# A change to a kernel

A Trainium2 kernel in raw Bass. Each change is traced through the code before it is run; then its result is given, and at the end why.

## The inputs

From the reference program:

~~~python
kernel_name = 'mk_decoder_postln_d1_seqx_r2_e0f250'
~~~

The reference program's inputs, by name, type and shape:

~~~text
x: float32 [8, 512, 512]
ctx_1024: float32 [8, 512, 512]
L0_attn_decay_logit: float32 [512]
L0_attn_W: float32 [512, 512]
L0_attn_b: float32 [512]
L0_attn_conv_w: float32 [512, 1, 5]
L0_attn_conv_b: float32 [512]
L0_xattn_igate_w: float32 [8, 1536]
L0_xattn_igate_b: float32 [8]
L0_xattn_fgate_w: float32 [8, 1536]
L0_xattn_fgate_b: float32 [8]
L0_xattn_ln_scale: float32 [512]
L0_ffn_r1_w: float32 [256, 518]
L0_ffn_r1_b: float32 [256]
L0_ffn_r2_w: float32 [32, 256]
L0_ffn_w_up: float32 [32, 2048, 512]
L0_ffn_w_down: float32 [32, 512, 1024]
L0_ffn_a_up: float32 [16, 256, 512]
L0_ffn_a_down: float32 [16, 512, 128]
~~~

## The kernel

This version passes the check below. Parts that the changes do not touch are left out, as marked.

~~~python
from contextlib import ExitStack
import concourse.bass as bass
# ... lines 3 to 8 stand in the diff
ACT = mybir.ActivationFunctionType
AX = mybir.AxisListType
P = 128
NB, T, D = 8, 512, 512
C = D // P
TB = T // P
NT = NB * TB
TAPS, PAD = 5, 2
NH, DH = 8, 64
NE, NG = 32, 16
# ... lines 19 to 22 left out
CAP = int(1.25 * NB * T / NE)
CAP2 = CAP - P
NTOK = NB * T
NSTAT = 6
GATE = 40
GROW = 72
NP = NH // 2
VW = DH + 1
# ... lines 31 to 37 left out
class Batch:
    def __init__(self, t, off):
        self.t, self.off, self.slot = t, off, off % 2
# ... lines 41 to 47 left out
    def landed(self, dmas=1):
        fixed = 16 * dmas * (self.off // 2 + 1)
        return fixed if isinstance(self.t, int) else self.t * (8 * dmas) + fixed
class Steps:
    def __init__(self, sem, names, lead=0):
        self.sem, self.names, self.lead, self.next = sem, names, lead, 0
        self.index = {n: i for i, n in enumerate(names)}
    def __call__(self, name):
        assert self.names[self.next] == name, (name, self.names[self.next])
        self.next = (self.next + 1) % len(self.names)
        return self.sem
    def at(self, name, b):
        per = len(self.names)
        return self.sem, b.line(per, self.lead * per + self.index[name] + 1)
    def start(self, eng):
        if self.lead:
            eng.sem_inc(self.sem, self.lead * len(self.names))
class Room:
    def __init__(self, arena, size, used=0):
        self.arena, self.size, self.used = arena, size, used
    def take(self, *shape, dt=F32):
# ... lines 69 to 75 stand in the diff
        if dt != F32:
            v = v.bitcast(dt)
        if len(shape) == 2:
            v = v.rearrange("p (a b) -> p a b", a=shape[0])
        if len(shape) == 3:
            v = v.rearrange("p (a b c) -> p a b c", a=shape[0], b=shape[1])
        return v
def run_pipeline(step):
    for n in range(NB + 2):
        step(Batch(0, n), a=n < NB, s=1 <= n <= NB, r=n >= 2, x1=n + 1 < NB, x2=n + 2 < NB)
# ... lines 86 to 94 left out
def decoder_kernel(nc, xT_d, kT_d, v_d, decay_d, WT_d, b_d, cw_d, cb_d, wi_d, wf_d, ib_d, fb_d, ln_d,
                   r1x_d, r1s_d, r1b_d, r2_d, wup_d, wdn_d, aup_d, adn_d, out_d):
    x2_d = nc.dram_tensor("x2_rows", (NTOK + CAP, D), F32, kind="Internal").ap()
    acc_d = nc.dram_tensor("acc_rows", (NTOK + CAP, D), F32, kind="Internal").ap()
    x2_q, acc_q = (t.rearrange("n (g d) -> (n g) d", g=C) for t in (x2_d, acc_d))
    ctx = ExitStack()
    with ctx:
        def sem(name):
            return ctx.enter_context(nc.semaphore(name))
        every = {e: [] for e in ("tensor", "vector", "scalar", "pool")}
        def steps(name, names, lead=3):
            p = Steps(sem(name), names, lead)
            every[name.split("_")[-1]].append(p)
            return p
# ... lines 109 to 114 left out
        ROOM = 51520
        arena = ctx.enter_context(nc.sbuf_tensor("arena", [P, ROOM], F32))
# ... lines 117 to 121 left out
        ident = keep.take(P)
# ... lines 123 to 126 left out
        w_all = keep.take(NT, 2)
        e_all = keep.take(NT, 2)
        tid_l = keep.take(2 * NE)
        w_l = keep.take(2 * NE)
        quarter = keep.take(1)
        idx_l = keep.take(2 * NE, dt=I32)
        iota_e = keep.take(NE)
        idx_g = [keep.take(2, dt=I32) for _ in range(2)]
        idx_s = [keep.take(2, dt=I32) for _ in range(2)]
        room = Room(arena, ROOM)
# ... lines 137 to 157 left out
        xT = room.take(C, T + 2 * PAD)
        ST = room.take(C, T)
        cv = room.take(C, T)
        x1 = [room.take(TB, D) for _ in range(2)]
        qT = [room.take(C, T) for _ in range(2)]
        kT = [room.take(C, T) for _ in range(2)]
        qs = [room.take(INT) for _ in range(2)]
        va = [room.take(TB, NH * VW + PVN - VW) for _ in range(2)]
        Dm = [room.take(2 * T) for _ in range(2)]
        vw = room.take(TB - 1, NH, VW)
        St = room.take(TB - 1, NP, VW)
        x2 = [room.take(TB, D) for _ in range(2)]
        x2T = room.take(C, T)
        raw = x2T.rearrange("p c t -> p (c t)").rearrange("p (a d) -> p a d", a=TB)
        hg = room.take(RM, T)
        wgv = hg[:, 0, 0:C * 32].rearrange("p (c g) -> p c g", c=C)
# ... lines 174 to 179 stand in the diff
        Fr = [room.take(INT, dt=BF16) for _ in range(2)]
        Ff = g_rel.rearrange("p a t -> p (a t)")
        Fm = room.take(INT, dt=BF16)
        gm = room.take(T)
        bfs = [room.take(T, dt=BF16) for _ in range(2)]
        gcol = [room.take(TB, NH) for _ in range(2)]
        en = [room.take(TB, NH) for _ in range(2)]
# ... lines 187 to 209 left out
        pr = room.take(TB, NE)
# ... lines 211 to 213 left out
        oh0 = room.take(TB, NE)
        oh1 = room.take(TB, NE)
        wsum = room.take(TB)
        Wb = bank[0:2]
        Tb = bank[2]
        Bb = bank[3]
# ... lines 220 to 225 left out
        st_x2 = [sem(f"st_x2_{i}") for i in range(2)]
        st_acc = [sem(f"st_acc{i}") for i in range(2)]
# ... lines 228 to 243 left out
        ga_a = steps("gate_scalar", ["parts", "ig", "abs", "relu", "exp", "log", "hi", "m0", "mid", "F", "Fhi", "gcol", "en", "w", "Fm", "Fmid"])
        ga_v = steps("gate_vector", ["cum", "g", "max", "neg", "r1", "lo", "Fr", "Flo"])
# ... lines 246 to 262 left out
        ro_v = steps("router_vector", ["above", "cnt", "extr0", "extr1", "msq", "var", "stats",
                                       "lmax", "lsub"])
        so_v = steps("softmax_vector", ["lsum", "lrec", "prob", "top", "at",
                                       "sum2", "rec2", "oh", "ohs", "save"])
        ro_p = steps("router_pool", ["clamp", "std", "l2"])
        b0 = Batch(0, 0)
        bl = Batch(0, NB - 1)
        xc = xT[:, :, PAD:PAD + T]
        room2 = Room(arena, ROOM)
        wu = [room2.take(C, 2 * INTER) for _ in range(2)]
        wd = [room2.take(J, D) for _ in range(2)]
        au = [room2.take(C, 2 * AINT) for _ in range(2)]
        ad = [room2.take(D) for _ in range(2)]
        late = room2.used
        scT = room2.take(NT // 4, P)
        cmpb = room2.take(NT // 4, P)
        scH = room2.take(NT // 4 * P, dt=BF16)
# ... lines 280 to 307 stand in the diff
        sg = [room3.take(CAP) for _ in range(2)]
        hact = room3.take(J + 1, CAP)
        yy = [room3.take(D + P) for _ in range(2)]
        room4 = Room(arena, ROOM)
        fin = [room4.take(TB, D) for _ in range(NB)]
        ln_st = [room4.take(TB, 6) for _ in range(2)]
        ln_mv = [room4.take(TB, 2) for _ in range(2)]
        ln_rs = [room4.take(TB) for _ in range(2)]
# ... lines 316 to 321 left out
        ld_ad = [sem(f"ld_adown{i}") for i in range(2)]
        ld_g = [sem(f"gathered{i}") for i in range(2)]
        st_y = sem("scattered")
        NSEL = MAXBIT + 1
# ... lines 326 to 340 stand in the diff
        up_v = steps("up_vector", [f"mul{j}" for j in range(J + 1)], 2)
        xr_t = steps("rowsin_tensor", ["x0", "x1"], 2)
        xr_a = steps("rowsin_scalar", ["x0", "x1"], 2)
        yr_t = steps("rowsout_tensor", ["y0", "y1"], 2)
# ... lines 345 to 347 left out
        ld_f = [sem(f"ld_fin{i}") for i in range(NB)]
# ... lines 349 to 355 left out
        def _(sp):
            for done in st_x2 + st_acc:
                sp.sem_inc(done, 16)
            def load_x(b):
                sp.wait_ge(*re_v.at(f"tap{TAPS - 2}_{C - 1}", b - 1))
# ... lines 361 to 367 left out
            def store_x2(b):
                sp.wait_ge(*n3_a.at(f"out{TB - 1}", b))
                for rows, done in ((x2_d, st_x2), (acc_d, st_acc)):
                    dst = rows[0:NTOK].rearrange("(n a p) d -> n p a d", a=TB, p=P)[b.line(1)]
                    sp.dma_start(dst, x2[b.slot]).then_inc(done[b.slot], 16)
# ... lines 373 to 379 left out
            for dst, src in ((a_dec, decay_d), (cw, cw_d), (cb, cb_d), (rb, b_d)):
                sp.dma_start(dst, src).then_inc(ld_first, 16)
# ... lines 382 to 384 left out
            for dst, src in ((wgq[:, :, 0:NH], wi_d[:, 0:C]), (wgk[:, :, 0:NH], wi_d[:, C:2 * C]),
# ... lines 386 to 389 left out
                sp.dma_start(dst, src).then_inc(ld_c, 16)
            for rows in (x2_d, acc_d):
                sp.dma_start(rows[NTOK:NTOK + P], zeros).then_inc(st_dum, 16)
                sp.dma_start(rows[NTOK + P:], zeros[0:CAP2]).then_inc(st_dum, 16)
# ... lines 394 to 396 left out
            sp.wait_ge(*so_v.at("save", bl))
            sp.wait_ge(*ro_t.at("lg", bl))
            for done in st_x2 + st_acc:
                sp.wait_ge(done, 16 * NB // 2 + 16)
# ... lines 401 to 416 left out
            for b in range(NB):
                src = acc_d[0:NTOK].rearrange("(n a p) d -> n p a d", a=TB, p=P)[b]
                sp.dma_start(fin[b], src).then_inc(ld_f[b], 16)
# ... lines 420 to 422 left out
            sp.wait_ge(st_f, 16 * NB)
        @block.tensor
        def _(pe):
            start(pe, "tensor")
            pe.wait_ge(ld_c, 16 * NCONST)
            pe.wait_ge(*cs_p.at("iota", b0))
            pe.wait_ge(*cs_v.at("gkv", b0))
            def broadcast_max(b, h):
                if h == 0:
                    pe.wait_ge(*ga_v.at("lo", b))
                    pe.wait_ge(*ga_a.at("mid", b))
# ... lines 434 to 439 left out
                pe.matmul(Bb[:, :], sel[:, h, :], bfs[b.slot], start=False, stop=True).then_inc(bc_t(f"bc{h}"), 1)
            def broadcast_decay(b, j):
# ... lines 442 to 445 left out
                pe.wait_ge(*ga_v.at("Flo", b))
                pe.wait_ge(*ga_a.at("Fmid", b))
                pe.matmul(Bb[:, 0:INT], selF[0:GROW, j, :], Fr[b.slot][0:GROW, :], start=True, stop=True)\
                    .then_inc(fb_t(f"f{j}"), 1)
            def retention(b, tb):
                pe.wait_ge(*re_v.at(f"tap{TAPS - 2}_{C - 1}", b))
# ... lines 452 to 458 left out
                rows = slice(tb * P, (tb + 1) * P)
# ... lines 460 to 487 left out
            def gates_sum(b):
                pe.wait_ge(*ga_a.at("parts", b))
                pe.matmul(Tb[0:GATE, :], gsum, gpart, start=True, stop=True).then_inc(ga_t("gates"), 1)
            def gate_columns(b):
                pe.wait_ge(*ga_v.at("neg", b))
# ... lines 493 to 497 left out
                m.then_inc(ga_t("cols"), 1)
            def state(b):
                pe.wait_ge(*ga_a.at("w", b))
                pe.wait_ge(*ga_v.at("Flo", b))
                pe.wait_ge(*ga_a.at("Fmid", b))
# ... lines 503 to 507 left out
                for q in range(TB - 1):
# ... lines 509 to 511 left out
                    for h in range(NH):
                        half = slice(h % 2 * DH, h % 2 * DH + DH)
# ... lines 514 to 516 left out
            def scores(b, j):
# ... lines 518 to 521 left out
                for tb in range(TB):
                    rows = slice(tb * P, (tb + 1) * P)
                    for r in range(2):
                        half = slice(r * DH, (r + 1) * DH)
# ... lines 526 to 528 left out
            def values(b, j):
# ... lines 530 to 546 left out
                for q in range(TB - 1):
                    for r in range(2):
                        half = slice(r * DH, (r + 1) * DH)
# ... lines 550 to 553 left out
            def router_in(b, before, tiles):
                for tb in tiles:
# ... lines 556 to 561 left out
                    else:
                        pe.wait_ge(*ro_a.at("lg", b - 1))
                        pe.wait_ge(*st_a.at("S0", bl))
                        pe.wait_ge(*st_v.at("S1", bl))
# ... lines 566 to 568 left out
            def router_stats(b, before):
                pe.wait_ge(*ro_v.at("stats", b))
                pe.wait_ge(*ro_p.at("l2", b))
                if before:
                    pe.wait_ge(*ga_a.at("relu", b + 2))
                else:
                    pe.wait_ge(*st_v.at("S2", bl))
# ... lines 576 to 661 left out
            pe.wait_ge(*so_v.at("save", bl))
            for half in range(2):
                for k in range(4):
                    m = pe.transpose(Wb[half][:, k * P:(k + 1) * P], sc_all[:, half * 4 + k, :], ident)
                m.then_inc(se_t(f"scT{half}"), 1)
# ... lines 667 to 675 stand in the diff
            pe.wait_ge(*se_v.at("masked", b0))
            for half in range(2):
                for k in range(4):
# ... lines 679 to 696 stand in the diff
                    pe.wait_ge(*xr_a.at(f"x{k}", e - 1))
                    for c in range(C * k, C + k):
                        at = c % C * P
                        m = pe.transpose(Xb[k][:, at:at + P], xg[e.slot][:, c * P:(c + 1) * P], ident)
                    m.then_inc(xr_t(f"x{k}"), 1)
            def up(e, j):
# ... lines 703 to 712 left out
                for g in range(2):
                    for c in range(C):
                        w = wu[e.slot][:, c, g * INTER + j * P:g * INTER + (j + 1) * P] if j < J else \
                            au[e.slot][:, c, g * AINT:(g + 1) * AINT]
                        m = pe.matmul(u[:, g * CAP:(g + 1) * CAP], w, xeT[:, c, :], start=(c == 0), stop=(c == C - 1))
# ... lines 718 to 742 left out
        def _(act):
# ... lines 744 to 755 left out
            def raw_rows(b, tb):
# ... lines 757 to 759 left out
                act.activation(raw[:, tb, :], Wb[tb % 2][:, :], ACT.Copy).then_inc(n1_a(f"raw{tb}"), 1)
# ... lines 761 to 787 left out
            def gates_0(b):
                act.wait_ge(*ga_t.at("parts", b))
                act.activation(gpart, Tb[:, :], ACT.Copy).then_inc(ga_a("parts"), 1)
            def gates_1(b):
                act.wait_ge(*ga_v.at("lo", b - 1))
                act.wait_ge(*ga_t.at("gates", b))
                act.activation(g_ig[0:NH], Tb[0:NH, :], ACT.Identity, bias=gbias[0:NH]).then_inc(ga_a("ig"), 1)
                act.activation(g_ab[0:NH], Tb[32:GATE, :], ACT.Abs, bias=gbias[32:GATE]).then_inc(ga_a("abs"), 1)
                act.activation(g_rl[0:NH], Tb[32:GATE, :], ACT.Relu, scale=-1.0, bias=nbias[32:GATE])\
                    .then_inc(ga_a("relu"), 1)
                act.wait_ge(*ga_a.at("abs", b))
                act.activation(g_ab[0:NH], g_ab[0:NH], ACT.Exp, scale=-1.0).then_inc(ga_a("exp"), 1)
                act.wait_ge(*ga_a.at("exp", b))
                act.activation(g_ab[0:NH], g_ab[0:NH], ACT.Ln, bias=1.0).then_inc(ga_a("log"), 1)
            def gates_3(b):
                act.wait_ge(*ga_v.at("max", b))
                act.wait_ge(*ga_v.at("Flo", b - 1))
                act.wait_ge(*bc_t.at(f"bc{NH - 1}", b - 2))
                act.activation(bfs[b.slot][0:NH], g_m[0:NH], ACT.Copy, scale=-1.0).then_inc(ga_a("hi"), 1)
            def gates_4(b):
                act.wait_ge(*ga_v.at("r1", b))
                act.activation(g_m0[0:NH], g_r[0:NH], ACT.Copy).then_inc(ga_a("m0"), 1)
                act.activation(bfs[b.slot][32:GATE], g_r[0:NH], ACT.Copy).then_inc(ga_a("mid"), 1)
            def gates_f(b):
                act.wait_ge(*ga_p.at("fromend", b))
                act.wait_ge(*fb_t.at(f"f{NP - 1}", b - 2))
                act.activation(Ff[0:NH], Ff[0:NH], ACT.Exp, scale=-1.0).then_inc(ga_a("F"), 1)
                act.wait_ge(*ga_a.at("F", b))
                act.activation(Fr[b.slot][0:NH], Ff[0:NH], ACT.Copy).then_inc(ga_a("Fhi"), 1)
            def gates_g(b):
                act.wait_ge(*ga_v.at("Fr", b))
                act.activation(Fm[0:NH], g_r[0:NH, 0:INT], ACT.Copy).then_inc(ga_a("Fm"), 1)
                act.activation(Fr[b.slot][32:GATE], g_r[0:NH, 0:INT], ACT.Copy).then_inc(ga_a("Fmid"), 1)
            def gates_5(b):
                act.wait_ge(*ga_t.at("cols", b))
# ... lines 823 to 825 left out
                cols = Tb[:, 0:TB * GROW].rearrange("p (a g) -> p a g", a=TB)
                act.activation(gcol[b.slot], cols[:, :, 0:NH], ACT.Copy).then_inc(ga_a("gcol"), 1)
                act.activation(en[b.slot], cols[:, :, 32:32 + NH], ACT.Exp).then_inc(ga_a("en"), 1)
                act.activation(wcol, cols[:, :, 64:64 + NH], ACT.Exp).then_inc(ga_a("w"), 1)
            def decays(b, h):
# ... lines 831 to 835 left out
                if h == 0:
                    act.wait_ge(*ga_a.at("gcol", b))
# ... lines 838 to 842 left out
            def first_state(b):
                act.wait_ge(*st_t.at("p0", b))
                act.activation(St[:, 0].rearrange("p j w -> p (j w)"), Wb[0][:, 0:SW], ACT.Copy).then_inc(st_a("S0"), 1)
# ... lines 846 to 854 left out
            def router_stats(b):
                act.wait_ge(*ro_t.at("st", b))
                act.activation(stT[0:NSTAT], Tb[0:NSTAT, :], ACT.Copy).then_inc(ro_a("st"), 1)
            def router_2(b, k):
                act.wait_ge(*ro_t.at("lg", b - 1))
                act.wait_ge(*ro_t.at(f"h{k}", b))
                act.activation(hg[:, k, :], Wb[k][:, :], ACT.Gelu, bias=r1b[:, k:k + 1]).then_inc(ro_a(f"h{k}"), 1)
# ... lines 862 to 866 left out
            def router_4(b):
                act.wait_ge(*ro_v.at("lsub", b))
                act.activation(pr, pr, ACT.Exp).then_inc(ro_a("exp"), 1)
# ... lines 870 to 943 left out
            def expert(e, first, last):
                for j in range(J + 1):
# ... lines 946 to 951 left out
                    act.activation(sg[k], Ub[k][:, 0:CAP], ACT.Silu).then_inc(up_a(f"silu{j}"), 1)
# ... lines 953 to 957 left out
        def _(dve):
# ... lines 959 to 977 left out
            def retained(b, c):
# ... lines 979 to 982 left out
                for i, k in enumerate(k for k in range(TAPS) if k != PAD):
                    if i:
                        dve.wait_ge(*re_v.at(f"tap{i - 1}_{c}", b))
                    dve.scalar_tensor_tensor(cv[:, c, :], xT[:, c, k:k + T], cw[:, c, k:k + 1], cv[:, c, :],
                                             ALU.mult, ALU.add).then_inc(re_v(f"tap{i}_{c}"), 1)
# ... lines 988 to 1003 left out
            def scale_queries(b, j):
# ... lines 1005 to 1009 left out
                dve.tensor_tensor(qs[j % 2], qT[b.slot][:, j, P:T], Bb[:, 0:INT], ALU.mult).then_inc(qs_v(f"qs{j}"), 1)
            def weigh_values(b):
                dve.wait_ge(*ga_a.at("w", b))
                dve.wait_ge(*st_t.at(f"p{TB - 2}", b - 1))
                dve.wait_ge(ld_v[b.slot], b.landed(TB))
                src = va[b.slot][:, 0:TB - 1, 0:NH * VW].rearrange("p a (h w) -> p a h w", h=NH)
                dve.tensor_tensor(vw, src, wcol[:, 0:TB - 1].unsqueeze(3).to_broadcast([P, TB - 1, NH, VW]), ALU.mult)\
                    .then_inc(st_v("vw"), 1)
            def later_states(b):
                for q in (1, 2):
# ... lines 1020 to 1029 left out
                    dve.tensor_tensor(St[:, q], St[:, q], new, ALU.add).then_inc(st_v(f"S{q}"), 1)
            def head_out(b, j):
                pv = Pp[:, :].rearrange("p (r t) -> p r t", r=2)[:, :, 0:TB * PVN].rearrange("p r (a w) -> p r a w", a=TB)
                dve.wait_ge(*pv_t.at(f"pv{j}", b))
                if j == 0:
                    dve.wait_ge(*ga_a.at("en", b))
# ... lines 1036 to 1038 left out
                    dve.wait_ge(st_x2[b.slot], b.landed())
                    dve.wait_ge(st_acc[b.slot], b.landed())
# ... lines 1041 to 1049 left out
                dve.tensor_scalar(den, den, CELL_EPS, None, ALU.add).then_inc(ev_v(f"eps{j}"), 1)
# ... lines 1051 to 1087 left out
            def gates_2(b):
                dve.wait_ge(*ga_a.at("log", b))
                dve.wait_ge(*ga_a.at("relu", b))
                dve.wait_ge(*ga_p.at("fromend", b - 1))
                dve.tensor_tensor_scan(g_cs[0:NH], g_rl[0:NH], g_ab[0:NH], 0.0, ALU.add, ALU.add).then_inc(ga_v("cum"), 1)
                dve.wait_ge(*ga_v.at("cum", b))
                dve.wait_ge(*ga_t.at("cols", b - 1))
                dve.tensor_tensor(gm[0:NH], g_ig[0:NH], g_cs[0:NH], ALU.add).then_inc(ga_v("g"), 1)
                dve.wait_ge(*ga_v.at("g", b))
                dve.tensor_tensor_scan(g_m[0:NH], gm[0:NH], gm[0:NH], -3.0e38, ALU.max, ALU.max).then_inc(ga_v("max"), 1)
                dve.wait_ge(*ga_v.at("max", b))
                dve.tensor_tensor(gm[32:GATE], g_cs[0:NH], g_m[0:NH], ALU.subtract).then_inc(ga_v("neg"), 1)
            def gates_3(b):
                dve.wait_ge(*ga_a.at("hi", b))
                dve.scalar_tensor_tensor(g_r[0:NH], g_m[0:NH], -1.0, bfs[b.slot][0:NH], ALU.mult, ALU.subtract)\
                    .then_inc(ga_v("r1"), 1)
            def gates_4(b):
                dve.wait_ge(*ga_a.at("m0", b))
                dve.tensor_tensor(bfs[b.slot][64:64 + NH], g_r[0:NH], g_m0[0:NH], ALU.subtract).then_inc(ga_v("lo"), 1)
            def gates_f(b):
                dve.wait_ge(*ga_a.at("Fhi", b))
                dve.wait_ge(*ga_a.at("mid", b))
                dve.wait_ge(*ga_v.at("lo", b))
                dve.tensor_tensor(g_r[0:NH, 0:INT], Ff[0:NH], Fr[b.slot][0:NH], ALU.subtract).then_inc(ga_v("Fr"), 1)
            def gates_g(b):
                dve.wait_ge(*ga_a.at("Fm", b))
                dve.tensor_tensor(Fr[b.slot][64:64 + NH], g_r[0:NH, 0:INT], Fm[0:NH], ALU.subtract).then_inc(ga_v("Flo"), 1)
            def router_sparse(b, part):
# ... lines 1116 to 1127 left out
                m.then_inc(ro_v("cnt"), 1)
            def router_extreme(b, k):
# ... lines 1130 to 1132 left out
                dve.tensor_reduce(st6[:, :, 2 + k], x2[b.slot], AX.X, (ALU.min, ALU.max)[k]).then_inc(ro_v(f"extr{k}"), 1)
            def router_stats(b):
# ... lines 1135 to 1139 left out
                dve.scalar_tensor_tensor(rvar, rsq, 1.0 / (D - 1.0), rt, ALU.mult, ALU.subtract).then_inc(ro_v("var"), 1)
                dve.tensor_scalar(st6[:, :, 0], rsum, 1.0 / D, None, ALU.mult)
                dve.wait_ge(*ro_v.at("cnt", b))
                dve.tensor_scalar(st6[:, :, 5], nz, 1.0 / D, None, ALU.mult).then_inc(ro_v("stats"), 1)
            def softmax_1(b):
                dve.wait_ge(*ro_a.at("lg", b))
                dve.wait_ge(*so_v.at("save", b - 1))
                dve.tensor_reduce(nmx, lg, AX.X, ALU.max).then_inc(ro_v("lmax"), 1)
# ... lines 1148 to 1150 left out
            def softmax_2(b):
                dve.wait_ge(*ro_a.at("exp", b))
                dve.tensor_reduce(wsum, pr, AX.X, ALU.add).then_inc(so_v("lsum"), 1)
# ... lines 1154 to 1159 left out
            def top_two(b):
# ... lines 1161 to 1167 left out
                dve.tensor_tensor(wsum, top8[:, :, 0], top8[:, :, 1], ALU.add).then_inc(so_v("sum2"), 1)
# ... lines 1169 to 1172 left out
                io = iota_e.unsqueeze(1).to_broadcast([P, TB, NE])
# ... lines 1174 to 1176 left out
                dve.tensor_tensor(tiles_of(w_all, b), top8[:, :, 0:2], wsum.unsqueeze(2).to_broadcast([P, TB, 2]),
                                  ALU.mult).then_inc(so_v("oh"), 1)
                dve.wait_ge(*so_v.at("oh", b))
                dve.tensor_tensor(oh0, oh0, oh1, ALU.add).then_inc(so_v("ohs"), 1)
# ... lines 1181 to 1186 left out
            def step(n, a, s, r, x1, x2):
# ... lines 1188 to 1249 left out
                if n.off == NB + 1:
                    softmax_2(n - 2)
                    top_two(n - 2)
            for c in range(C):
                retained(b0, c)
                if c == 0:
                    dve.wait_ge(ld_c, 16 * NCONST)
                    dve.tensor_scalar(nbias[32:GATE], gbias[32:GATE], -1.0, None, ALU.mult)
                    dve.tensor_tensor(wgk, wgk, wgv, ALU.add).then_inc(cs_v("gkv"), 1)
# ... lines 1259 to 1264 stand in the diff
                    .then_inc(se_v(f"scT{half}"), 1)
            for c in range(C):
                dve.memset(quarter[CAP2 * c:CAP2 * (c + 1)], float(c))
            dve.memset(thr, 1 << MAXBIT).then_inc(se_v("thr"), 1)
            dve.wait_ge(*se_v.at("scT1", b0))
            upper = scT.rearrange("p a b -> p (a b)").bitcast(BF16).rearrange("p (n k) -> p n k", k=2)[:, :, 1]
# ... lines 1271 to 1279 stand in the diff
                dve.wait_ge(*se_v.at(f"bit{i}", b0))
                below = 1 << (MAXBIT - i - 1) if i < NSEL - 1 else 0
                dve.scalar_tensor_tensor(thr, bit, below, thr, ALU.bitwise_xor, ALU.bitwise_xor)\
                    .then_inc(se_v(f"thr{i}"), 1)
                dve.wait_ge(*se_v.at(f"thr{i}", b0))
            dve.tensor_scalar(gt, scT, thf, None, ALU.is_gt, ALU.add, accum_out=cnt).then_inc(se_v("gt"), 1)
            dve.wait_ge(*se_t.at("gtc", b0))
            dve.tensor_scalar(need, Tb[:, 0:1], -1.0, float(CAP), ALU.mult, ALU.add).then_inc(se_v("need"), 1)
            dve.tensor_scalar(off, thf, 0.0, 2.0, ALU.is_equal, ALU.mult).then_inc(se_v("off"), 1)
            dve.wait_ge(*se_v.at("off", b0))
            dve.tensor_tensor(off, off, thf, ALU.add).then_inc(se_v("eqthr"), 1)
            dve.wait_ge(*se_v.at("eqthr", b0))
            dve.tensor_scalar(eq, scT, off, None, ALU.is_equal).then_inc(se_v("eq"), 1)
            dve.wait_ge(*se_v.at("eq", b0))
            def flat(ap):
                return ap.rearrange("p a b -> p (a b)")
            one_row = ones.to_broadcast([P, NT // 4 * P])
            dve.tensor_tensor_scan(flat(cmpb), one_row, flat(eq), 0.0, ALU.mult, ALU.add).then_inc(se_v("eqscan"), 1)
            dve.wait_ge(*se_t.at("eqo", b0))
            dve.tensor_copy(base, Tb[:, 0:1]).then_inc(se_v("eqoff"), 1)
            dve.wait_ge(*se_v.at("eqoff", b0))
            dve.tensor_scalar(cmpb, cmpb, base, need, ALU.add, ALU.is_le).then_inc(se_v("eqok"), 1)
            dve.wait_ge(*se_v.at("eqok", b0))
            dve.tensor_tensor(cmpb, cmpb, eq, ALU.mult).then_inc(se_v("eqsel"), 1)
            dve.wait_ge(*se_v.at("eqsel", b0))
            dve.tensor_tensor(gt, gt, cmpb, ALU.add).then_inc(se_v("sel"), 1)
            dve.wait_ge(*se_v.at("sel", b0))
            dve.tensor_tensor_scan(flat(pos), one_row, flat(gt), 0.0, ALU.mult, ALU.add).then_inc(se_v("scan"), 1)
            dve.wait_ge(*se_t.at("selo", b0))
            dve.tensor_copy(base, Tb[:, 0:1]).then_inc(se_v("selbase"), 1)
            dve.wait_ge(*se_v.at("selbase", b0))
            dve.scalar_tensor_tensor(pos, pos, base, gt, ALU.add, ALU.mult).then_inc(se_v("masked"), 1)
            for half in range(2):
                dve.wait_ge(*se_t.at(f"posT{half}", b0))
# ... lines 1314 to 1369 stand in the diff
                dve.wait_ge(*yr_t.at("y0", e))
                dve.tensor_scalar(yy[e.slot][:, 0:D], Yb[0][:, :], w[:, 0:1], None, ALU.mult).then_inc(yr_v("y0"), 1)
                dve.wait_ge(*yr_t.at("y1", e))
                dve.tensor_scalar(yy[e.slot][:, D:], Yb[1][:, 0:P], w[:, 1:2], None, ALU.mult).then_inc(yr_v("y1"), 1)
            def expert(e, first, last):
                for j in range(J + 1):
# ... lines 1376 to 1379 left out
                    u = Ub[k][:, CAP:2 * CAP]
# ... lines 1381 to 1389 left out
            for i in range(NB + 1):
                if i < NB:
# ... lines 1392 to 1409 left out
        def _(pool):
            start(pool, "pool")
            def select(ap, pattern, base_, mult, op, fill, done):
                pool.affine_select(out=ap, in_=ap, pattern=pattern, compare_op=op, fill=fill, base=base_,
                                   channel_multiplier=mult).then_inc(done, 1)
            pool.memset(ident, 0.0).then_inc(cs_p("ident0"), 1)
# ... lines 1416 to 1431 left out
            pool.tensor_copy(identh, ident).then_inc(cs_p("identh"), 1)
            pool.memset(gsum, 0.0).then_inc(cs_p("gsum0"), 1)
            last = "gsum0"
            for c in range(C):
                for k in range(2):
                    pool.wait_ge(*cs_p.at(last, b0))
                    last = f"gs{c}{k}"
                    select(gsum[:, 32 * k:32 * k + NH], [[-1, NH]], -32 * c - NH * k, 1, ALU.not_equal, 1.0, cs_p(last))
            pool.iota(iota_e, pattern=[[1, NE]], base=0, channel_multiplier=0,
                      allow_small_or_imprecise_dtypes=True).then_inc(cs_p("iota"), 1)
            pool.wait_ge(*cs_v.at("misc", b0))
            def power(var, rs, eps, done_eps, wait_eps, done):
                pool.tensor_scalar(rs, var, eps, None, ALU.add).then_inc(done_eps, 1)
                pool.wait_ge(*wait_eps)
                pool.tensor_tensor(rs, rs, negh, ALU.pow).then_inc(done, 1)
            def affine(mv, rs, nb, done, b, tail):
                pool.tensor_scalar(rs, mv[:, :, 1], LN_EPS, None, ALU.add).then_inc(done("eps" + tail), 1)
                pool.tensor_scalar(nb, mv[:, :, 0], -1.0, None, ALU.mult).then_inc(done("minus" + tail), 1)
                pool.wait_ge(*done.at("eps" + tail, b))
                pool.tensor_tensor(rs, rs, negh, ALU.pow).then_inc(done("rstd" + tail), 1)
                pool.wait_ge(*done.at("rstd" + tail, b))
                pool.wait_ge(*done.at("minus" + tail, b))
                pool.tensor_tensor(nb, nb, rs, ALU.mult).then_inc(done("shift" + tail), 1)
# ... lines 1455 to 1460 left out
            def gate_chunks(b):
                pool.wait_ge(*ga_v.at("max", b))
                pool.wait_ge(*ga_t.at("cols", b - 1))
                pool.wait_ge(*ga_v.at("Fr", b - 1))
                pool.wait_ge(*ro_p.at("l2", b - 2))
                pool.wait_ge(*n1_p.at("shift", b))
                m3 = g_m[0:NH].rearrange("p (a t) -> p a t", a=TB)
                gm3 = gm.rearrange("p (a t) -> p a t", a=TB)
                ends = m3[:, 0:TB - 1, P - 1:P].to_broadcast([NH, TB - 1, P])
                pool.tensor_tensor(gm3[64:64 + NH, 0:TB - 1], gm3[0:NH, 0:TB - 1], ends, ALU.subtract)\
# ... lines 1471 to 1476 stand in the diff
                    power(mv2[:, :, 1], rs2, LN_EPS, l2_p("eps2"), l2_p.at("eps2", n - 2), l2_p("rstd2"))
                if r:
                    pool.wait_ge(*l2_v.at("aggr3", n - 2))
                    affine(mv3, rs3, nb3, l2_p, n - 2, "3")
                if a:
                    pool.wait_ge(*n1_v.at("aggr", n))
                    pool.wait_ge(*n1_a.at(f"out{TB - 1}", n - 1))
                    affine(mv1, rs1, nb1, n1_p, n, "")
                if r:
# ... lines 1486 to 1508 stand in the diff
                pool.wait_ge(*xr_t.at("x1", e - 2))
                columns(e, idx_g, ig_p("copy"))
                pool.wait_ge(*ig_p.at("copy", e))
                hold(pool)
                for k, (cols, rows) in enumerate(((slice(0, D), x2_d), (slice(D, D + P), x2_q))):
                    pool.indirect_dma_start(out=xg[e.slot][:, cols], out_offset=None, in_=rows,
                                            in_offset=bass.IndirectOffsetOnAxis(ap=idx_g[e.slot][:, k:k + 1], axis=0))\
                        .then_inc(ld_g[e.slot], 16)
            def scatter(e):
                if e.off:
# ... lines 1519 to 1523 left out
                for k, (cols, rows) in enumerate(((slice(0, D), acc_d), (slice(D, D + P), acc_q))):
                    pool.indirect_dma_start(out=rows,
                                            out_offset=bass.IndirectOffsetOnAxis(ap=idx_s[e.slot][:, k:k + 1], axis=0),
                                            in_=yy[e.slot][:, cols], in_offset=None, compute_op=ALU.add)\
                        .then_inc(st_y, 16)
            pool.wait_ge(*lf_v.at("idx", b0))
# ... lines 1530 to 1590 left out
~~~

## The check

Each version is built for the chip and then run in the instruction-level simulator with its race detector on. The run must end, and the outputs must be finite and agree with the reference within bounds. A version can fail by a data race, a semaphore race, a deadlock, NaN or inf, wrong values, a read of memory that it has not written, or a refusal by the build. The simulator fills memory that was never written with NaN and refuses most reads of bytes that still belong to an earlier tile.

## Change 1, to the kernel above

~~~diff
--- before.py
+++ after.py
@@ -3,6 +3,7 @@
 from concourse import mybir
 F32 = mybir.dt.float32
 BF16 = mybir.dt.bfloat16
+F16 = mybir.dt.float16
 I32 = mybir.dt.int32
 U32 = mybir.dt.uint32
 ALU = mybir.AluOpType
@@ -69,7 +70,7 @@
         n = 1
         for s in shape:
             n *= s
-        words = n if dt != BF16 else (n + 1) // 2
+        words = n if dt not in (BF16, F16) else (n + 1) // 2
         at, self.used = self.used, self.used + words + words % 2
         assert self.used <= self.size, (self.used, self.size)
         v = self.arena[:, at:at + words]
@@ -174,6 +175,7 @@
         junk2 = hg.rearrange("p k t -> p (k t)").bitcast(BF16).rearrange("p (a d) -> p a d", a=TB)
         stT = room.take(T)
         zeros = room.take(2 * D)
+        g_at = room.used
         g_ab, g_rl, g_ig, g_cs, g_m, g_r = (room.take(T) for _ in range(6))
         g_m0 = room.take(T, dt=BF16)
         g_rel = room.take(TB - 1, P)
@@ -280,28 +282,37 @@
         cmpH = room2.take(NT // 4 * P, dt=BF16)
         thr = room2.take(1, dt=I32)
         bit = room2.take(1, dt=I32)
-        cnt = room2.take(1)
+        cnt = room2.take(2, dt=F16)[:, 0:1]
         need = room2.take(1)
         gt = room2.take(NT // 4, P)
         eq = room2.take(NT // 4, P)
         pos = room2.take(NT // 4, P)
         base = room2.take(1)
-        blk = room2.take(P)
-        low = room2.take(P)
-        posT = room2.take(NT, NE)
-        ohk = room2.take(NT, NE)
+        prod = eq.rearrange("p a t -> p (a t)").rearrange("p (t e) -> p t e", t=NT)
+        posT = gt.rearrange("p a t -> p (a t)").rearrange("p (t e) -> p t e", t=NT)
         emp = room2.take(2 * NE)
         off = room2.take(1)
         slot = room2.take(2, NT)
-        shi = room2.take(2, NT)
-        slo = room2.take(2, NT)
-        tid = room2.take(NT)
-        iota_h = room2.take(2 * NE)
-        iota_l = room2.take(P)
-        iota_s = room2.take(2 * NE)
         LG = 8
-        Lh = [room2.take(LG, P) for _ in range(2)]
-        Hh = [room2.take(LG, 2, 2 * NE) for _ in range(2)]
+        TERMS = 5
+        oh = room2.take(2, NT, NE, dt=BF16)
+        hh = room2.take(2 * NT * TERMS * NE, dt=BF16).rearrange("p (k t x e) -> p k t x e", k=2, t=NT, x=TERMS)
+        wh = room2.take(NT, 2, dt=BF16)
+        wm = room2.take(NT, 2, dt=BF16)
+        wl = room2.take(NT, 2, dt=BF16)
+        wr = room2.take(NT, 2)
+        Lh = [room2.take(LG, CAP, dt=BF16) for _ in range(3)]
+        rest = room2.take(TERMS * NE, dt=BF16)
+        assert room2.used <= g_at
+        early = Room(arena, g_at + 4 * T, g_at)
+        blk = early.take(P)
+        low = early.take(P)
+        blk_f = early.take(P, dt=F16)
+        blk_h = early.take(P, dt=BF16)
+        iota_l = early.take(CAP, dt=BF16)
+        iota_s = early.take(2 * NE)
+        row_in = early.take(1)
+        row_at = early.take(NT)
         room3 = Room(arena, ROOM, late)
         xg = [room3.take(D + P) for _ in range(2)]
         xeT = room3.take(C, CAP)
@@ -326,15 +337,16 @@
         se_v = steps("sel_vector", ["scT0", "scT1", "thr", "upper"] +
                      [x for i in range(NSEL) for x in (f"cmp{i}", f"bit{i}", f"thr{i}")] +
                      ["gt", "need", "off", "eqthr", "eq", "eqscan", "eqoff", "eqok", "eqsel", "sel", "scan",
-                      "selbase", "masked", "posT0", "posT1", "oh0", "pr0", "s0", "oh1", "pr1", "s1",
-                      "hi", "lo_", "hi2"], 0)
+                      "selbase", "masked", "posT0", "posT1", "pr0", "s0", "pr1", "s1"], 0)
         se_p = steps("sel_pool", ["blk0", "blk1", "low1", "blk2", "blk3", "low2", "blk4", "blk5", "low3", "blk6",
                                   "blk7", "iotas"], 0)
+        hh_v = steps("choice_vector", [f"r{i}" for i in range(29)], 0)
         se_t = steps("sel_tensor", ["scT0", "scT1"] + [f"cnt{i}" for i in range(NSEL)] +
                      ["gtc", "eqo", "selo", "posT0", "posT1"], 0)
-        li_v = steps("list_vector", [f"{x}{i}" for i in range(2 * NT // LG) for x in ("oh", "w", "t")], 0)
+        li_v = steps("list_vector", [f"oh{i}" for i in range(2 * NT // LG)], 0)
         li_t = steps("list_tensor", [f"m{i}" for i in range(2 * NT // LG)], 0)
-        lf_v = steps("listfin_vector", ["tid", "w", "empty", "fill", "rows", "spread_w", "idx"], 0)
+        lf_v = steps("listfin_vector", ["rest", "copied0", "mid0", "w0", "copied1", "mid1", "w1", "empty", "fill",
+                                        "rows", "idx"], 0)
         lf_t = steps("listfin_tensor", ["spread"], 0)
         up_t = steps("up_tensor", [f"up{j}" for j in range(J + 1)], 2)
         up_a = steps("up_scalar", [f"silu{j}" for j in range(J + 1)], 2)
@@ -667,9 +679,9 @@
             pe.wait_ge(*se_p.at("iotas", b0))
             for i in range(NSEL):
                 pe.wait_ge(*se_v.at(f"cmp{i}", b0))
-                pe.matmul(Tb[:, 0:1], blk, cnt, start=True, stop=True).then_inc(se_t(f"cnt{i}"), 1)
+                pe.matmul(Tb[:, 0:1], blk_f, cnt, start=True, stop=True).then_inc(se_t(f"cnt{i}"), 1)
             last = slice(P - 1, P)
-            for name, w, after, col in (("gtc", blk, "gt", cnt), ("eqo", low, "eqscan", cmpb[:, NT // 4 - 1, last]),
+            for name, w, after, col in (("gtc", blk_f, "gt", cnt), ("eqo", low, "eqscan", cmpb[:, NT // 4 - 1, last]),
                                         ("selo", low, "scan", pos[:, NT // 4 - 1, last])):
                 pe.wait_ge(*se_v.at(after, b0))
                 pe.matmul(Tb[:, 0:1], w, col, start=True, stop=True).then_inc(se_t(name), 1)
@@ -679,18 +691,19 @@
                     m = pe.transpose(Wb[half][:, k * P:(k + 1) * P], pos[:, half * 4 + k, :], ident)
                 m.then_inc(se_t(f"posT{half}"), 1)
             for i in range(2 * NT // LG):
-                pe.wait_ge(*li_v.at(f"t{i}", b0))
+                pe.wait_ge(*li_v.at(f"oh{i}", b0))
+                k, lh = i * LG // NT, Lh[i % 3]
                 for j in range(LG):
-                    m = pe.matmul(Tb[:, 0:4 * NE], Lh[i % 2][:, j], Hh[i % 2][:, j].rearrange("p a b -> p (a b)"),
-                                  start=(i + j == 0), stop=(i * LG + j == 2 * NT - 1))
+                    cols = hh[:, k, i * LG % NT + j].rearrange("p x e -> p (x e)")
+                    pe.matmul(Tb[:, 0:TERMS * NE], lh[:, j, 0:P], cols, start=(i + j == 0), stop=(i * LG + j == 2 * NT - 1))
+                for j in range(LG):
+                    cols = hh[:, k, i * LG % NT + j].rearrange("p x e -> p (x e)")
+                    c = slice(CAP2 * (j % C), CAP2 * (j % C + 1))
+                    m = pe.matmul(Bb[c, 0:TERMS * NE], lh[:, j, P:CAP], cols, start=(i * LG + j < C),
+                                  stop=(i * LG + j >= 2 * NT - C))
                 m.then_inc(li_t(f"m{i}"), 1)
-            pe.wait_ge(*lf_v.at("rows", b0))
-            for k, src in enumerate((tid_l, w_l)):
-                rest = src.rearrange("p (e k) -> p e k", k=2)[0:CAP2, :, 1]
-                for c in range(C):
-                    m = pe.matmul(Bb[CAP2 * c:CAP2 * (c + 1), k * NE:(k + 1) * NE], ident[0:CAP2, 0:CAP2], rest,
-                                  start=True, stop=True)
-            m.then_inc(lf_t("spread"), 1)
+            pe.wait_ge(*lf_v.at("rest", b0))
+            pe.matmul(Wb[0][:, 0:TERMS * NE], blk_h, rest, start=True, stop=True).then_inc(lf_t("spread"), 1)
             def rows_in(e):
                 pe.wait_ge(ld_g[e.slot], e.landed(2))
                 for k in range(2):
@@ -1259,6 +1272,8 @@
             run_pipeline(step)
             dve.wait_ge(*so_v.at("save", bl))
             dve.wait_ge(*se_p.at("iotas", b0))
+            for done in st_x2 + st_acc:
+                dve.wait_ge(done, 16 * NB // 2 + 16)
             for half in range(2):
                 dve.wait_ge(*se_t.at(f"scT{half}", b0))
                 dve.tensor_copy(scT[:, half * 4:half * 4 + 4, :], Wb[half][:, :].rearrange("p (k t) -> p k t", k=4))\
@@ -1271,9 +1286,43 @@
             dve.tensor_copy(scH, upper).then_inc(se_v("upper"), 1)
             dve.wait_ge(*se_v.at("upper", b0))
             thf = thr.bitcast(F32)
+            def choices(i):
+                half = NT // 2
+                if i < 4:
+                    k, tiles = i // 2, slice(i % 2 * half, i % 2 * half + half)
+                    dve.tensor_tensor(oh[:, k, tiles], iota_e.unsqueeze(1).to_broadcast([P, half, NE]),
+                                      e_all[:, tiles, k:k + 1].to_broadcast([P, half, NE]), ALU.is_equal)\
+                        .then_inc(hh_v(f"r{i}"), 1)
+                elif i == 4:
+                    dve.tensor_copy(wh, w_all).then_inc(hh_v("r4"), 1)
+                elif i == 5:
+                    dve.wait_ge(*hh_v.at("r4", b0))
+                    dve.tensor_tensor(wr, w_all, wh, ALU.subtract).then_inc(hh_v("r5"), 1)
+                elif i == 6:
+                    dve.wait_ge(*hh_v.at("r5", b0))
+                    dve.tensor_copy(wm, wr).then_inc(hh_v("r6"), 1)
+                elif i == 7:
+                    dve.wait_ge(*hh_v.at("r6", b0))
+                    dve.tensor_tensor(wl, wr, wm, ALU.subtract).then_inc(hh_v("r7"), 1)
+                elif i < 28:
+                    x, k, tiles = (i - 8) % TERMS, (i - 8) // TERMS // 2, (i - 8) // TERMS % 2
+                    tiles = slice(tiles * half, tiles * half + half)
+                    dve.wait_ge(*hh_v.at("r7", b0))
+                    if x == 0:
+                        op = dve.tensor_scalar(hh[:, k, tiles, 0], oh[:, k, tiles], row_in, None, ALU.mult)
+                    else:
+                        by = row_at[:, tiles].unsqueeze(2) if x == 1 else (wh, wm, wl)[x - 2][:, tiles, k:k + 1]
+                        op = dve.tensor_tensor(hh[:, k, tiles, x], oh[:, k, tiles], by.to_broadcast([P, half, NE]), ALU.mult)
+                    op.then_inc(hh_v(f"r{i}"), 1)
+                elif i == 28:
+                    last_rows = iota_s.rearrange("p (e k) -> p e k", k=2)[:, :, 1]
+                    dve.scalar_tensor_tensor(last_rows, quarter.to_broadcast([P, NE]), -float(CAP2), last_rows,
+                                             ALU.mult, ALU.add).then_inc(hh_v("r28"), 1)
+                    dve.memset(slot, 0.0)
             for i in range(NSEL):
                 src, out = (scH, cmpH) if MAXBIT - i >= 16 else (scT, cmpb)
                 dve.tensor_scalar(out, src, thf, None, ALU.is_ge, ALU.add, accum_out=cnt).then_inc(se_v(f"cmp{i}"), 1)
+                choices(i)
                 dve.wait_ge(*se_t.at(f"cnt{i}", b0))
                 dve.tensor_scalar(bit, Tb[:, 0:1], float(CAP), float(1 << (MAXBIT - i)), ALU.is_lt, ALU.mult)\
                     .then_inc(se_v(f"bit{i}"), 1)
@@ -1314,56 +1363,51 @@
                 dst = posT.rearrange("p (g k) e -> p k g e", g=4)[:, half * 4:half * 4 + 4]
                 dve.tensor_copy(dst, Wb[half][:, :].rearrange("p (k g e) -> p k g e", k=4, g=4))\
                     .then_inc(se_v(f"posT{half}"), 1)
-            io = iota_e.unsqueeze(1).to_broadcast([P, NT, NE])
+            def list_rows(i):
+                k = i * LG // NT
+                if i >= 3:
+                    dve.wait_ge(*li_t.at(f"m{i - 3}", b0))
+                dve.wait_ge(*se_v.at(f"s{k}", b0))
+                for j in range(LG):
+                    t = i * LG % NT + j
+                    m = dve.tensor_scalar(Lh[i % 3][:, j], iota_l, slot[:, k, t:t + 1], None, ALU.is_equal)
+                m.then_inc(li_v(f"oh{i}"), 1)
+            dve.wait_ge(*se_v.at("posT1", b0))
             for k in range(2):
                 if k:
                     dve.wait_ge(*se_v.at("s0", b0))
-                dve.tensor_tensor(ohk, io, e_all[:, :, k:k + 1].to_broadcast([P, NT, NE]), ALU.is_equal)\
-                    .then_inc(se_v(f"oh{k}"), 1)
-                dve.wait_ge(*se_v.at(f"oh{k}", b0))
-                dve.tensor_tensor(ohk, ohk, posT, ALU.mult).then_inc(se_v(f"pr{k}"), 1)
+                dve.tensor_tensor(prod, oh[:, k], posT, ALU.mult).then_inc(se_v(f"pr{k}"), 1)
                 dve.wait_ge(*se_v.at(f"pr{k}", b0))
-                dve.tensor_reduce(slot[:, k, :], ohk, AX.X, ALU.add).then_inc(se_v(f"s{k}"), 1)
-            dve.wait_ge(*se_v.at("s1", b0))
-            dve.tensor_scalar(shi, slot, float(P), None, ALU.is_gt).then_inc(se_v("hi"), 1)
-            dve.wait_ge(*se_v.at("hi", b0))
-            dve.scalar_tensor_tensor(slo, shi, -float(P), slot, ALU.mult, ALU.add).then_inc(se_v("lo_"), 1)
-            dve.scalar_tensor_tensor(shi, e_all.rearrange("p t k -> p k t"), 2.0, shi, ALU.mult, ALU.add)\
-                .then_inc(se_v("hi2"), 1)
-            dve.wait_ge(*se_v.at("hi2", b0))
-            for i in range(2 * NT // LG):
-                k, tiles = i * LG // NT, slice(i * LG % NT, i * LG % NT + LG)
-                if i >= 2:
-                    dve.wait_ge(*li_t.at(f"m{i - 2}", b0))
-                lh, hh = Lh[i % 2], Hh[i % 2]
-                dve.tensor_tensor(lh, iota_l.unsqueeze(1).to_broadcast([P, LG, P]),
-                                  slo[:, k, tiles].unsqueeze(2).to_broadcast([P, LG, P]), ALU.is_equal)
-                dve.tensor_tensor(hh[:, :, 0, :], iota_h.unsqueeze(1).to_broadcast([P, LG, 2 * NE]),
-                                  shi[:, k, tiles].unsqueeze(2).to_broadcast([P, LG, 2 * NE]), ALU.is_equal)\
-                    .then_inc(li_v(f"oh{i}"), 1)
-                dve.wait_ge(*li_v.at(f"oh{i}", b0))
-                dve.tensor_tensor(hh[:, :, 1, :], hh[:, :, 0, :],
-                                  w_all[:, tiles, k:k + 1].to_broadcast([P, LG, 2 * NE]), ALU.mult).then_inc(li_v(f"w{i}"), 1)
-                dve.wait_ge(*li_v.at(f"w{i}", b0))
-                dve.tensor_tensor(hh[:, :, 0, :], hh[:, :, 0, :],
-                                  tid[:, tiles].unsqueeze(2).to_broadcast([P, LG, 2 * NE]), ALU.mult)\
-                    .then_inc(li_v(f"t{i}"), 1)
+                dve.tensor_reduce(slot[:, k, :], prod, AX.X, ALU.add).then_inc(se_v(f"s{k}"), 1)
+                if k == 0:
+                    list_rows(0)
+                    list_rows(1)
+            for i in range(2, 2 * NT // LG):
+                list_rows(i)
+            pairs = [t.rearrange("p (e k) -> p e k", k=2) for t in (tid_l, w_l, idx_l)]
             dve.wait_ge(*li_t.at(f"m{2 * NT // LG - 1}", b0))
-            dve.tensor_copy(tid_l, Tb[:, 0:2 * NE]).then_inc(lf_v("tid"), 1)
-            dve.tensor_copy(w_l, Tb[:, 2 * NE:4 * NE]).then_inc(lf_v("w"), 1)
-            dve.wait_ge(*lf_v.at("tid", b0))
+            dve.tensor_copy(rest, Bb[:, 0:TERMS * NE]).then_inc(lf_v("rest"), 1)
+            for k, found in enumerate((Tb, Wb[0])):
+                if k:
+                    dve.wait_ge(*lf_t.at("spread", b0))
+                terms = [found[:, x * NE:(x + 1) * NE] for x in range(TERMS)]
+                dve.tensor_copy(pairs[0][:, :, k], terms[0])
+                dve.tensor_copy(pairs[1][:, :, k], terms[2]).then_inc(lf_v(f"copied{k}"), 1)
+                dve.wait_ge(*lf_v.at(f"copied{k}", b0))
+                dve.tensor_tensor(pairs[0][:, :, k], pairs[0][:, :, k], terms[1], ALU.add)
+                dve.tensor_tensor(pairs[1][:, :, k], pairs[1][:, :, k], terms[3], ALU.add).then_inc(lf_v(f"mid{k}"), 1)
+                dve.wait_ge(*lf_v.at(f"mid{k}", b0))
+                dve.tensor_tensor(pairs[1][:, :, k], pairs[1][:, :, k], terms[4], ALU.add).then_inc(lf_v(f"w{k}"), 1)
+            dve.wait_ge(*lf_v.at("mid1", b0))
             dve.tensor_scalar(emp, tid_l, 0.0, None, ALU.is_equal).then_inc(lf_v("empty"), 1)
             dve.wait_ge(*lf_v.at("empty", b0))
             dve.tensor_tensor(emp, emp, iota_s, ALU.mult).then_inc(lf_v("fill"), 1)
             dve.wait_ge(*lf_v.at("fill", b0))
             dve.scalar_tensor_tensor(tid_l, tid_l, -1.0, emp, ALU.add, ALU.add).then_inc(lf_v("rows"), 1)
             dve.wait_ge(*lf_v.at("rows", b0))
-            dve.tensor_copy(idx_l, tid_l)
-            dve.wait_ge(*lf_t.at("spread", b0))
-            dve.tensor_copy(w_l.rearrange("p (e k) -> p e k", k=2)[:, :, 1], Bb[:, NE:2 * NE]).then_inc(lf_v("spread_w"), 1)
-            dve.wait_ge(*lf_v.at("spread_w", b0))
-            dve.tensor_scalar(idx_l.rearrange("p (e k) -> p e k", k=2)[:, :, 1], Bb[:, 0:NE], float(C), quarter,
-                              ALU.mult, ALU.add).then_inc(lf_v("idx"), 1)
+            dve.tensor_copy(pairs[2][:, :, 0], pairs[0][:, :, 0])
+            dve.tensor_scalar(pairs[2][:, :, 1], pairs[0][:, :, 1], float(C), quarter, ALU.mult, ALU.add)\
+                .then_inc(lf_v("idx"), 1)
             def rows_out(e):
                 dve.wait_ge(*is_p.at("copy", e - 1))
                 w = w_l.rearrange("p (e k) -> p e k", k=2)[:, e.line(1)]
@@ -1471,6 +1515,24 @@
                     .then_inc(ga_p("toend"), 1)
                 pool.wait_ge(*ga_p.at("toend", b))
                 pool.tensor_tensor(g_rel[0:NH], m3[:, 1:], ends, ALU.subtract).then_inc(ga_p("fromend"), 1)
+            def selection_tables():
+                pool.wait_ge(*ga_a.at("Fmid", bl))
+                pool.wait_ge(*ga_v.at("Flo", bl))
+                pool.memset(blk, 0.0)
+                pool.memset(low, 0.0).then_inc(se_p("blk0"), 1)
+                for i, d in enumerate((0, -1, 1, -2, 2, -3, 3)):
+                    pool.wait_ge(*se_p.at(f"blk{i}", b0))
+                    if d < 0:
+                        select(low, [[-1, P]], -32 * d, 1, ALU.not_equal, 1.0, se_p(f"low{-d}"))
+                    select(blk, [[-1, P]], -32 * d, 1, ALU.not_equal, 1.0, se_p(f"blk{i + 1}"))
+                pool.wait_ge(*se_p.at("blk7", b0))
+                pool.tensor_copy(blk_f, blk)
+                pool.tensor_copy(blk_h, blk)
+                pool.iota(iota_l, pattern=[[1, CAP]], base=1, channel_multiplier=0, allow_small_or_imprecise_dtypes=True)
+                pool.iota(row_in, pattern=[[0, 1]], base=1, channel_multiplier=1, allow_small_or_imprecise_dtypes=True)
+                pool.iota(row_at, pattern=[[P, NT]], base=0, channel_multiplier=0, allow_small_or_imprecise_dtypes=True)
+                pool.iota(iota_s.rearrange("p (e k) -> p e k", k=2), pattern=[[0, NE], [P, 2]], base=NTOK + 1,
+                          channel_multiplier=1, allow_small_or_imprecise_dtypes=True).then_inc(se_p("iotas"), 1)
             def step(n, a, s, r, x1, x2):
                 if r:
                     pool.wait_ge(*l2_v.at("aggr2", n - 2))
@@ -1486,23 +1548,13 @@
                     roots(n - 2)
                 if a:
                     gate_chunks(n)
+                if n.off == NB:
+                    selection_tables()
             run_pipeline(step)
             pool.wait_ge(*so_v.at("save", bl))
             pool.wait_ge(*ro_t.at("lg", bl))
             for done in st_x2 + st_acc:
                 pool.wait_ge(done, 16 * NB // 2 + 16)
-            pool.memset(blk, 0.0)
-            pool.memset(low, 0.0).then_inc(se_p("blk0"), 1)
-            for i, d in enumerate((0, -1, 1, -2, 2, -3, 3)):
-                pool.wait_ge(*se_p.at(f"blk{i}", b0))
-                if d < 0:
-                    select(low, [[-1, P]], -32 * d, 1, ALU.not_equal, 1.0, se_p(f"low{-d}"))
-                select(blk, [[-1, P]], -32 * d, 1, ALU.not_equal, 1.0, se_p(f"blk{i + 1}"))
-            pool.iota(iota_l, pattern=[[1, P]], base=1, channel_multiplier=0, allow_small_or_imprecise_dtypes=True)
-            pool.iota(iota_h, pattern=[[1, 2 * NE]], base=0, channel_multiplier=0, allow_small_or_imprecise_dtypes=True)
-            pool.iota(tid, pattern=[[P, NT]], base=1, channel_multiplier=1, allow_small_or_imprecise_dtypes=True)
-            pool.iota(iota_s.rearrange("p (e k) -> p e k", k=2), pattern=[[0, NE], [P, 2]], base=NTOK + 1,
-                      channel_multiplier=1, allow_small_or_imprecise_dtypes=True).then_inc(se_p("iotas"), 1)
             def columns(e, ix, done):
                 pool.tensor_copy(ix[e.slot], idx_l.rearrange("p (e k) -> p e k", k=2)[:, e.line(1)]).then_inc(done, 1)
             def gather(e):
~~~

### Trace

1. Hunks in order.
- `F16`, and `take` counts F16 as half words.
- `g_at` records the offset of `g_ab`.
- room2: `cnt` becomes F16. `posT` aliases `gt`, `prod` aliases `eq`. `oh`, `hh`, `wh/wm/wl`, `wr`, three `Lh` and `rest` are new. `early` overlays `g_ab..g_cs` with `blk, low, blk_f, blk_h, iota_l, iota_s, row_in, row_at`.
- Steps: `se_v` loses entries, `hh_v` is new, `li_v` and `lf_v` are renamed.
- PE: counts use `blk_f`; list matmuls go to Tb and Bb; spread goes to `Wb[0]`.
- DVE: extra store waits, `choices`, `list_rows`, new finish.
- Pool: `selection_tables` moves to pipeline step `n.off == NB`.

2. Sizes. CAP = 160, CAP2 = 32, NT = 32, C = 4. `early` takes 128+128+64+64+80+64+2+32 = 562 words of 2048, covering all of `g_ab` and 50 words of `g_rl`. `oh` is 1024 words, `hh` 5120, `Lh` 3·640, `rest` 80. The bound `assert room2.used <= g_at` needs INTER and AINT, which are left out. The printed room takes before `g_at` sum to more than 36000 words, and room2 after `late` needs about 14500, so weights up to about 21000 words fit. No printed line contradicts it.

3. Can Pool overwrite gate data still in use? `selection_tables` waits `ga_a.at("Fmid", bl)` and `ga_v.at("Flo", bl)`, each the last name of its list. The last printed reader of `g_ab` and `g_rl` is the "cum" scan on DVE, earlier than Flo. ACT's writes up to "log" precede "cum". Aliases of `g_ab` in lines 187 to 209 are left out. The printed users are ordered.

4. Can that wait deadlock? It stands at the end of Pool step 8. In a middle step, `gate_chunks(n)` waits `ga_v.at("Fr", n-1)` in the same place. So Fr of the previous batch is reachable without Pool's next step, and Fm, Fmid and Flo follow from "Fr" with no Pool wait except on signals given by step 7, `fromend` among them. The ACT and DVE step bodies are left out, but the printed chain has no cycle.

5. Names on `se_p`: blk0; d=0 gives blk1; d=-1 low1, blk2; then blk3; low2, blk4; blk5; low3, blk6; blk7; iotas. This matches the list of 12. The copies to `blk_f` and `blk_h` follow `wait blk7`. They carry no increment, but each Pool core takes instructions in order, and "iotas" completes only when all eight cores are done (the Trainium skill, GPSIMD reference). They are visible to waiters.

6. DVE now starts room2 writes without Pool's late waits. It waits `save` of bl, "iotas", and the four store semaphores at 16·8//2+16 = 80, which equals 16 initial plus four stores of 16. Its first room2 write follows `se_t.at("scT0")`, which PE issues after all its pipeline work; matmuls complete in program order. Pool's step 9 products feed router statistics and the stored rows, both upstream of those waits. This closes.

7. `cnt` in F16: each partition sums 8·128 = 1024 flags at most, exact in fp16. `blk_f` and `cnt` are both fp16 and PSUM sums in fp32, at most 4096. The "eqo" and "selo" pairs stay fp32 on both sides. Is a 2-byte `accum_out` refused by the builder? The Trainium skill names only int32 as rejected for accumulator reads. Whether a low-precision check covers this operand is not printed; it remains a residual risk.

8. `choices(i)` emits r0 to r28 when NSEL ≥ 29. MAXBIT is left out; probabilities up to 1.0 (0x3F800000) have top bit 29, giving NSEL = 30. Trip 0 writes `oh[:,0,0:16]`, trip 4 `wh`, and 5 `wr = w_all - wh`, 6 `wm` and 7 `wl`, each of these three behind a wait on its predecessor. Trip 8: x=0, k=0, tiles 0..15. Trip 27: x=4, k=1, tiles 16..31; 20 blocks fill `hh` completely. Trip 28 turns `iota_s[...,1]` into NTOK+129+p-32·quarter = NTOK+129+(p mod 32); `quarter` was set by memsets well before. `row_in` ≤ 128 and `row_at` multiples of 128 up to 3968 are exact in bf16.

9. Is `cnt` overwritten early? cmp{i+1} comes after `wait cnt{i}`, and `choices` never touches it. Closed.

10. Aliases. `gt` is last read by "masked". `posT` is written after PE's posT transposes, which wait "masked". `eq` is last read by "eqsel", and `prod` is written after `wait posT1`. For k=1, `wait s0` orders the reduce's read before `prod` is rewritten. The `se_v` order pr0, s0, pr1, s1 matches.

11. List loop, i = 0..7. `Lh[i%3]`: i=3 waits m0 before reusing buffer 0; i=7 waits m4 before buffer 1. At i=3, PE can finish m0 because oh0 was given already and posT1 transposes precede it. `slot[:,0]` is ready by "s0" for i<4, `slot[:,1]` by "s1" for i≥4. Unselected rows have slot 0, and `iota_l` starts at 1, so no match. PE reads `hh[:, k, i*8%32+j]`, the same tile that `list_rows` uses; in-order DVE completion behind oh{i} covers `hh`.

12. PSUM. Tb holds one group, start at i=j=0, stop at index 63. Bb holds four groups at partitions 0, 32, 64, 96: start for indices 0..3, stop for 60..63. `first_mm` clears bank × quadrants written (the Trainium skill, PSUM), so each start clears only its own quadrant. M=32 matches 32 partitions. The width of 160 fp32 fits a bank.

13. Finish. Each (slot, expert) has one token, so Bb entries are a single term or zero and `rest` in bf16 is exact. `blk_h[p,q]` is 1 where p ≡ q mod 32, so `Wb[0]` receives the quadrant total on all 128 partitions. Three bf16 weight parts restore about 24 bits. PE's write to `Wb[0]` follows "rest", after DVE's posT0 read. While PE writes `Wb[0]`, DVE reads Tb, another bank.

14. Finish order: rest, copied0, mid0, w0, copied1, mid1, w1, empty, fill, rows, idx matches the calls. `empty` waits mid1, after both id sums. Id = row_at + row_in, minus 1 in "rows". Empty entries get NTOK+1+p or NTOK+129+p mod 32, minus 1, inside NTOK+160. The second index is id·4 + quarter, matching `x2_q`. Each `tensor_tensor` there has at most one PSUM input.

15. room3 overlays scT and its neighbours; the gather waits lf "idx", by which time PE has finished m7 and spread. Closed.

16. Weighing: the riskiest new access is Pool's early write over `g_ab`/`g_rl` during the pipeline, closed by the waits on "Fmid" and "Flo" of bl. Residual doubts are an fp16 accumulator refusal, the room2 assertion, and aliases in left-out lines. None follows from the printed code, so a pass is forecast.

Verdict before the run: it passes the check (chance of passing: 77 in 100).

### Result

The version passed the check. It also gave the right result on a Trainium2 chip.

## Why change 1 passed

A near version failed with a data race:

~~~text
RaceCondition: Single-core race (core 0)
READ(arena) without proper synchronization with prior op WRITE(arena) which is DVE instruction #1201, but this READ is only synchronized with DVE instructions through #1200.
Prior Instruction I-7866 : DVE TensorCopy wait:S[sel_tensor]>=36 out=[dt.float32@arena_set+30728:[[51520, 128], [32, 4], [256, 4], [1, 32]]] in=[dt.float32@bank0_set:[[512, 128], [1, 512]]]  update:S[sel_vector]++1
Current Instruction I-7869 : DVE TensorTensor out=[dt.float32@arena_set+31752:[[51520, 128], [1, 1024]]] in=[dt.bfloat16@arena_set+67864:[[103040, 128], [1, 1024]], dt.float32@arena_set+30728:[[51520, 128], [1, 1024]]] op=AluOpType.mult  update:S[sel_vector]++1
~~~

From that version to this one:

~~~diff
--- before.py
+++ after.py
@@ -1373,4 +1373,5 @@
                     m = dve.tensor_scalar(Lh[i % 3][:, j], iota_l, slot[:, k, t:t + 1], None, ALU.is_equal)
                 m.then_inc(li_v(f"oh{i}"), 1)
+            dve.wait_ge(*se_v.at("posT1", b0))
             for k in range(2):
                 if k:
~~~

The change most easily breaks at the first `prod` product. `dve.tensor_tensor(prod, oh[:, k], posT, ALU.mult)` reads `posT`, which DVE has just filled with two `tensor_copy` instructions counted as `posT0` and `posT1`. The added `dve.wait_ge(*se_v.at("posT1", b0))` orders that read. `se_v` is cumulative, so the wait covers both copies.

The near version lacks only this line. Its message names I-7866, a TensorCopy from bank0 to arena+30728, and I-7869, which multiplies the bf16 operand with arena+30728 into arena+31752. The destination has no half-1 offset, so I-7866 is the `posT0` copy. The read was synchronized only through DVE #1200, and the copy is #1201.

In the kernel before the change, the `ohk` one-hot stood between copy and product. The product waited for `oh0`, a later count on the same `se_v`, which also covered both copies. The one-hots now come from `choices`, so that wait went with them. The rule comes from the message and the Trainium skill's VectorE page: program order, even with the DRAIN, does not make a same-engine read-after-write safe.

For `k=1`, the wait on `s0` protects `prod`.

The trace in hindsight. The forecast was right. Step 10 decided it, with "`prod` is written after `wait posT1`", though it tied that line to the reuse of `eq` and did not spell out the read of `posT`. Step 16 ranked Pool's early write as riskier; no run shown tests the "Fmid" and "Flo" waits. The pass settles step 7's doubt about a 2-byte `accum_out` and step 2's about `assert room2.used <= g_at`. The message's `sel_tensor` count of 36 for `posT0` is NSEL + 6, so NSEL is 30, as step 8 inferred from a left-out MAXBIT. Steps 2, 3, 4 and 8 leaned partly on left-out lines; the aliases that step 3 could not see caused no reported fault.

To carry over. When a change moves a computation away from between a DVE write and its DVE reader, check whether the wait removed with it was also, through a cumulative semaphore, the only one ordering that read.
